# A change to a kernel

A Trainium2 kernel in raw Bass. Each change is traced through the code before it is run; then its result is given, and at the end why.

## The inputs

From the reference program:

~~~python
kernel_name = 'mk_gps_d1_gnn_r8_85d112'
~~~

The reference program's inputs, by name, type and shape:

~~~text
x: float32 [1250, 1024]
src: int32 [40000]
dst: int32 [40000]
L0_gnn_rms_w: float32 [1024]
L0_gnn_W_down: float32 [1024, 256]
L0_gnn_Wl: float32 [256, 256]
L0_gnn_Wr: float32 [256, 256]
L0_gnn_att: float32 [4, 64]
L0_gnn_W_up: float32 [256, 1024]
L0_mix_Wq: float32 [1024, 1024]
L0_mix_bq: float32 [1024]
L0_mix_Wk: float32 [1024, 1024]
L0_mix_bk: float32 [1024]
L0_mix_Wv: float32 [1024, 1024]
L0_mix_bv: float32 [1024]
L0_mix_Wo: float32 [1024, 1024]
L0_mix_bo: float32 [1024]
L0_ffn_gate_w: float32 [512, 1024]
L0_ffn_up_w: float32 [512, 1024]
L0_ffn_down_w: float32 [1024, 512]
L0_ffn_s_in: float32 [1]
L0_ffn_s_in_down: float32 [1]
~~~

## The kernel

This version passes the check below. Parts that the changes do not touch are left out, as marked.

~~~python
from contextlib import ExitStack
import concourse.bass as bass
from concourse import mybir
ALU = mybir.AluOpType
ACT = mybir.ActivationFunctionType
AX = mybir.AxisListType
F32 = mybir.dt.float32
I32 = mybir.dt.int32
BF16 = mybir.dt.bfloat16
F32R = mybir.dt.float32r
ds = bass.ds
N, D = 1250, 1024
E = 40000
HID, HEADS = 256, 4
DH = HID // HEADS
FF = 512
P = 128
# ... lines 18 to 23 stand in the diff
GP = 4
NPAIR = -(-(NT + NC - 1) // GP) * GP
NG = NPAIR // GP
PB = 3
XW = HID + HEADS
PANELS = D // P
TILES = [(0, 417), (417, 417), (834, 416)]
SLOTS = 5
# ... lines 32 to 34 left out
PAD_DST = 4000.0
# ... lines 36 to 38 left out
assert NC * C == N and NJ * PERJ + 1 == NG and NPAIR <= PB * P
class Tensors:
    pass
class Steps:
    def __init__(self, eng, sem):
        self.eng, self.sem, self.base, self.n = eng, sem, 0, 0
    def mark(self, ins):
        self.n += 1
        ins.then_inc(self.sem, 1)
        return self.base + self.n
    def wait(self, value=None):
        self.eng.wait_ge(self.sem, self.base + self.n if value is None else value)
    def do(self, ins):
        self.mark(ins)
        self.wait()
def allocate(nc, ctx):
    k = Tensors()
    def sb(name, shape, dt=F32):
        return ctx.enter_context(nc.sbuf_tensor(name, shape, dt))
    k.src_list = nc.dram_tensor("src_list", (ROWS, TE), I32, kind="Internal").ap()
    k.dst_list = nc.dram_tensor("dst_list", (ROWS, TE), I32, kind="Internal").ap()
    k.xl_rows = nc.dram_tensor("xl_rows", (N, XW), F32, kind="Internal").ap()
    k.local_rows = nc.dram_tensor("local_rows", (PB * P, TE), BF16, kind="Internal").ap()
    k.chunk_list = nc.dram_tensor("chunk_list", (PB, P), I32, kind="Internal").ap()
    k.xn_t = sb("xn_t", [P, KC, N])
# ... lines 64 to 66 left out
    parts = k.parts = sb("parts", [P, NC * 2 * HID])
    k.xr_parts = parts[0:C, :].bitcast(F32R).rearrange("p (c s w) -> p c s w", c=NC, s=2)
    k.sums = parts[:, 0:PB * P * EXTW].rearrange("p (i w) -> p i w", w=EXTW)
    k.xl_keep = sb("xl_keep", [C, NC, XW])
    k.self_score = sb("self_score", [C, NC, HEADS])
    k.src_idx = sb("src_idx", [P, PB * P], I32)
    k.dst_local = sb("dst_local", [P, PB * P])
    k.key_t = sb("key_t", [P, PB, TE])
    k.chunk_row = sb("chunk_row", [1, PB * P], I32)
    k.score = sb("score", [P, PB * P, HEADS])
# ... lines 77 to 83 left out
    k.w_tile = k.score[:, :, :].rearrange("p (a i) h -> p a (i h)", a=3)
    k.work = parts[:, PB * P * EXTW:PB * P * EXTW + 3 * 512].rearrange("p (a i) -> p a i", a=3)
    return k
def allocate_late(nc, ctx, k):
# ... lines 88 to 93 left out
    k.gnn_t = sb("gnn_t", [P, 2, N])
def prepare(nc, a, k):
    xn_t, big, ident, ident_b, xr_parts, xl_keep = k.xn_t, k.big, k.ident, k.ident_b, k.xr_parts, k.xl_keep
    self_score, src_idx, dst_local, key_t, chunk_row, att_b = k.self_score, k.src_idx, k.dst_local, k.key_t, k.chunk_row, k.att_b
    kv, bias_qkv, part_iota, src_list, dst_list, xl_rows = k.kv, k.bias_qkv, k.part_iota, k.src_list, k.dst_list, k.xl_rows
    local_rows, chunk_list, x_all = k.local_rows, k.chunk_list, k.x_all
    with ExitStack() as ctx:
        def S(name, shape, dt=F32):
            return ctx.enter_context(nc.sbuf_tensor(name, shape, dt))
        def ps(name, shape, dt=F32, ctx=ctx):
            return ctx.enter_context(nc.psum_tensor(name, shape, dt))
        def sem(name, ctx=ctx):
            return ctx.enter_context(nc.semaphore(name))
        wd = S("wd", [P, KC, HID])
        wlr = S("wlr", [P, 2, 2 * HID])
        rms_col = S("rms_col", [P, KC])
        ones = S("ones", [P, P])
        stats = S("stats", [C, NC, 2, 6])
        mean_var = S("mean_var", [C, NC, 2])
        sm = S("sm", [C, 8, NC])
        rstd = S("rstd", [C, NC])
        rn = S("rn", [C, NC])
        xd = S("xd", [C, HID])
        xd_t = S("xd_t", [P, 2, C])
        xr = S("xr", [C, 2, HID])
        prod = S("prod", [C, HID])
        att06 = S("att06", [P, HID])
# ... lines 121 to 129 stand in the diff
        chunk_of = S("chunk_of", [P, PB])
        chunk_125 = S("chunk_125", [P, PB])
        cmp9 = S("cmp9", [P, NC - 1])
        nine = S("nine", [P, NC - 1])
        tile_of = S("tile_of", [P, PB])
        tile_i = S("tile_i", [P, PB], I32)
        chunk_i = S("chunk_i", [P, PB], I32)
        rows_d = S("rows_d", [P, PB, TE], I32)
        rows_s = S("rows_s", [P, PB, TE], I32)
        rows_df = S("rows_df", [P, PB, TE])
        rows_sf = S("rows_sf", [P, PB, TE])
        local_t = S("local_t", [P, PB, TE])
        local_b = S("local_b", [P, PB, TE], BF16)
        valid = S("valid", [P, PB, TE])
        pad_i = S("pad_i", [1, 2, 512], I32)
        ps_t = ps("ps_t", [P, 2, 2, 512], ctx=ctx)
        ps_d = ps("ps_d", [P, 512], ctx=ctx)
# ... lines 147 to 152 stand in the diff
        s_list = sem("s_list", ctx)
        s_pad = sem("s_pad", ctx)
        s_dsti = sem("s_dsti", ctx)
        s_v = sem("s_v", ctx)
        s_a = sem("s_a", ctx)
        s_g = sem("s_g", ctx)
        s_sq = sem("s_sq", ctx)
        s_root = sem("s_root", ctx)
# ... lines 161 to 175 left out
        s_cnt = sem("s_cnt", ctx)
        s_cntp = sem("s_cntp", ctx)
        s_tile = sem("s_tile", ctx)
        s_rows = sem("s_rows", ctx)
        s_local = sem("s_local", ctx)
        s_lt = sem("s_lt", ctx)
        s_lst = sem("s_lst", ctx)
        s_crow = sem("s_crow", ctx)
# ... lines 184 to 190 stand in the diff
                sp.dma_start(wlr[:, :, 0:HID], a["L0_gnn_Wl"].rearrange("(k p) n -> p k n", p=P)).then_inc(s_w, 16)
                sp.dma_start(wlr[:, :, HID:], a["L0_gnn_Wr"].rearrange("(k p) n -> p k n", p=P)).then_inc(s_w, 16)
                sp.dma_start(rms_col[:, :], a["L0_gnn_rms_w"].rearrange("(k p) -> p k", p=P), allow_slow_non_contiguous=True).then_inc(s_w, 16)
# ... lines 194 to 206 stand in the diff
                sp.dma_start(chunk_row[:, :], chunk_list.rearrange("(a b) p -> a (b p)", a=1)).then_inc(s_crow, 16)
                sp.wait_ge(s_local, 1)
                sp.dma_start(local_rows.rearrange("(b p) t -> p b t", b=PB), local_b[:, :, :]).then_inc(s_crow, 16)
                for c in range(NC):
                    sp.wait_ge(s_rowx, c + 1)
# ... lines 212 to 224 stand in the diff
                nc.gpsimd.tensor_copy(ident_b[:, :], ident[:, :]).then_inc(s_const, 1)
                nc.gpsimd.memset(ones[:, :], 1.0).then_inc(s_const, 1)
                nc.gpsimd.iota(pair_iota[:, :], pattern=[[P, PB]], base=0, channel_multiplier=1,
                               allow_small_or_imprecise_dtypes=True).then_inc(s_const, 1)
                nc.gpsimd.iota(part_iota[:, :], pattern=[[1, 1]], base=0, channel_multiplier=1,
                               allow_small_or_imprecise_dtypes=True).then_inc(s_const, 1)
                nc.gpsimd.iota(nine[:, :], pattern=[[1, NC - 1]], base=1, channel_multiplier=0,
                               allow_small_or_imprecise_dtypes=True).then_inc(s_const, 1)
                nc.gpsimd.memset(kv[:, :, :], 0.0).then_inc(s_const, 1)
                pool.wait_ge(s_tile, 1)
                pool.wait_ge(s_list, 64)
                for b in range(PB):
                    for rows, lst in ((rows_d, dst_list), (rows_s, src_list)):
                        nc.gpsimd.indirect_dma_start(
                            out=rows[:, b, :], out_offset=None, in_=lst,
                            in_offset=bass.IndirectOffsetOnAxis(ap=tile_i[:, b:b + 1], axis=0)).then_inc(s_rows, 16)
                for c in range(NC):
                    pool.wait_ge(s_hi, c + 1)
                    nc.gpsimd.tensor_tensor(xr_parts[:, c, 1, :], xr[:, c % 2, :], xr_parts[:, c, 0, :].bitcast(F32),
                                            ALU.subtract).then_inc(s_parts, 1)
# ... lines 245 to 251 stand in the diff
                    if c >= 2:
                        pe.wait_ge(s_xt, c - 1)
                    for kk in range(KC):
                        t = pe.transpose(ps_t[:, c % 2, kk // 4, (kk % 4) * C:(kk % 4) * C + C],
                                         x_all[:, c, kk * P:(kk + 1) * P], ident[0:C, 0:C])
                    t.then_inc(s_tr, 1)
                transposes(0)
                for c in range(NC):
# ... lines 260 to 267 left out
                    for kk in range(KC):
                        t = pe.matmul(ps_d[0:C, 0:HID], xn_t[:, kk, C * c:C * c + C], wd[:, kk, :],
# ... lines 270 to 274 left out
                    for kk in range(2):
                        t = pe.transpose(ps_s[:, kk * C:(kk + 1) * C], xd[:, kk * P:(kk + 1) * P], ident[0:C, 0:C])
# ... lines 277 to 285 left out
                for i, t3 in enumerate((rows_sf, local_t)):
                    for b in range(PB):
                        t = pe.transpose(ps_t[:, i, 0, b * P:(b + 1) * P], t3[:, b, :], ident[:, :])
                t.then_inc(s_lt, 1)
            @block.scalar
            def _(act):
# ... lines 292 to 294 left out
                for c in range(NC):
                    act.wait_ge(s_tr, c + 1)
                    for h in range(2):
                        t = act.activation(xn_t[:, 4 * h:4 * h + 4, C * c:C * c + C],
                                           ps_t[:, c % 2, h, 0:4 * C].rearrange("p (k n) -> p k n", k=4), ACT.Copy)
# ... lines 300 to 305 left out
                    act.activation(xd[:, :], ps_d[0:C, 0:HID], ACT.Copy, scale=rn[:, c:c + 1]).then_inc(s_xd, 1)
# ... lines 307 to 309 left out
                    act.activation(xd_t[:, :, :], ps_s[:, 0:2 * C].rearrange("p (k n) -> p k n", k=2), ACT.Copy).then_inc(s_xdts, 1)
                    act.wait_ge(s_lr, c + 1)
                    if c >= 2:
                        act.wait_ge(s_rowx, c - 1)
                        act.wait_ge(s_parts, c - 1)
                    act.activation(xl_keep[:, c, 0:HID], ps_lr[0:C, 0:HID], ACT.Copy)
                    act.activation(xr[:, c % 2, :], ps_lr[0:C, HID:], ACT.Copy).then_inc(s_xlr, 1)
                    act.wait_ge(s_xlr, c + 1)
                    act.activation(xr_parts[:, c, 0, :], xr[:, c % 2, :], ACT.Copy).then_inc(s_hi, 1)
# ... lines 319 to 330 stand in the diff
                for kk in range(KC):
                    v.tensor_scalar(wd[:, kk, :], wd[:, kk, :], rms_col[:, kk:kk + 1], None, ALU.mult).then_inc(s_wd, 1)
                v.wait_ge(s_cntp, 1)
                v.wait_ge(s_const, 6)
                q.do(v.tensor_scalar(bounds[:, 0, :], ps_c[:, 0:NC - 1], 1.0 / TE, 63.5 / TE, ALU.mult, ALU.subtract))
                q.do(v.tensor_scalar(bounds[:, 1, :], bounds[:, 0, :], 12582912.0, 12582912.0, ALU.add, ALU.subtract))
                q.do(v.tensor_scalar(bounds[:, 0, :], bounds[:, 1, :], float(NT - 1), None, ALU.min))
                q.do(v.tensor_tensor(bounds[:, 1, :], bounds[:, 0, :], nine[:, :], ALU.add))
                for b in range(PB):
                    q.do(v.tensor_scalar(cmp9[:, :], bounds[:, 1, :], pair_iota[:, b:b + 1], None, ALU.is_le, ALU.add,
                                         accum_out=chunk_of[:, b:b + 1]))
                q.do(v.tensor_tensor(tile_of[:, :], pair_iota[:, :], chunk_of[:, :], ALU.subtract))
                q.do(v.tensor_scalar(tile_i[:, :], tile_of[:, :], float(ROWS - 1), None, ALU.min))
                v.sem_inc(s_tile, 1)
                q.do(v.tensor_copy(chunk_i[:, :], chunk_of[:, :]))
                v.sem_inc(s_tile, 1)
                q.do(v.tensor_scalar(chunk_125[:, :], chunk_of[:, :], float(C), None, ALU.mult))
                for c in range(NC):
                    v.wait_ge(s_x, 16 * NC)
                    for h in range(2):
                        q.mark(v.bn_stats(stats[:, c, h, :], x_all[:, c, h * 512:(h + 1) * 512]))
                q.wait()
                for c in range(NC):
                    q.mark(v.bn_aggr(mean_var[:, c, :], stats[:, c, :, :].rearrange("p a b -> p (a b)")))
                q.wait()
                def inv_root(i, dst):
                    v.sem_inc(s_sq, 1)
# ... lines 358 to 361 left out
                    q.do(v.tensor_scalar(sm[:, 7, :], sm[:, 6, :], -0.5, 1.5, ALU.mult, ALU.add))
                    q.do(v.tensor_tensor(dst, sm[:, 4, :], sm[:, 7, :], ALU.mult))
                q.do(v.tensor_scalar(sm[:, 0, :], mean_var[:, :, 1], 1e-5, None, ALU.add))
# ... lines 365 to 367 left out
                q.do(v.tensor_scalar(sm[:, 2, :], sm[:, 6, :], 1e-6, None, ALU.add))
                for c in range(2):
                    v.tensor_scalar(x_all[:, c, :], x_all[:, c, :], mean_var[:, c, 0:1], rstd[:, c:c + 1],
                                    ALU.subtract, ALU.mult).then_inc(s_norm, 1)
                inv_root(1, rn[:, :])
                v.sem_inc(s_rn, 1)
                for c in range(2, NC):
                    v.tensor_scalar(x_all[:, c, :], x_all[:, c, :], mean_var[:, c, 0:1], rstd[:, c:c + 1],
                                    ALU.subtract, ALU.mult).then_inc(s_norm, 1)
                v.wait_ge(s_rows, 16 * 6)
                q.mark(v.tensor_copy(rows_sf[:, :, :], rows_s[:, :, :]))
                q.do(v.tensor_copy(rows_df[:, :, :], rows_d[:, :, :]))
                for b in range(PB):
                    q.mark(v.tensor_scalar(local_t[:, b, :], rows_df[:, b, :], chunk_125[:, b:b + 1], None, ALU.subtract))
                q.wait()
                q.do(v.tensor_copy(local_b[:, :, :], local_t[:, :, :]))
                v.sem_inc(s_local, 2)
                q.do(v.tensor_scalar(valid[:, :, :], local_t[:, :, :], 0.0, None, ALU.is_ge))
                q.do(v.scalar_tensor_tensor(out=valid[:, :, :], in0=local_t[:, :, :], scalar=float(C), in1=valid[:, :, :],
                                            op0=ALU.is_lt, op1=ALU.mult))
                q.do(v.scalar_tensor_tensor(out=key_t[:, :, :], in0=rows_df[:, :, :], scalar=1.0, in1=valid[:, :, :],
                                            op0=ALU.add, op1=ALU.mult))
                for c in range(NC):
# ... lines 391 to 396 left out
                    v.sem_inc(s_rowx, 1)
# ... lines 398 to 407 left out
def score(nc, a, k):
# ... lines 409 to 416 left out
    BATCH = [(0, 4), (4, 4), (8, 2)]
    with ExitStack() as ctx:
# ... lines 419 to 422 left out
        def sem(name):
            return ctx.enter_context(nc.semaphore("score_" + name))
# ... lines 425 to 441 left out
        ps_t = ps("ps_t", [P, 512])
# ... lines 443 to 464 left out
        with nc.Block() as block:
            @block.sync
            def _(sp):
                def local(g, s, j):
                    sp.wait_ge(s_mt, g + 1)
                    sp.dma_start(local_bc[:, s % 2, :], local_flat[:, ds(g * (GP * TE), GP * TE)].to_broadcast([C, GP * TE])
                                 ).then_inc(s_loc[s % 2], 16)
                with sp.Fori(0, NJ) as j:
                    for s in range(PERJ):
                        local(j * PERJ + s, s, j)
                        if s == 0:
                            sp.wait_ge(s_mix, 6 * j + 3)
                            sp.dma_start(wk[:, :, :], wk_dram[:, :, ds(j * P, P)]).then_inc(s_wk, 16)
                        if s == 3:
                            sp.wait_ge(s_mix, 6 * j + 6)
                            sp.dma_start(wv[:, :, :], wv_dram[:, :, ds(j * P, P)]).then_inc(s_wv, 16)
                        if s == 5:
                            sp.wait_ge(s_wm, j + 1)
                            for i in range(3):
                                sp.dma_start(w_tile[:, i, :], w_rows[i][ds(j * P, P), :]).then_inc(s_wt, 16)
                for s in range(2):
                    local(NG - 1 + s, s, NJ)
            @block.gpsimd
            def _(pool):
                nc.gpsimd.memset(v_t[:, :], 0.0).then_inc(s_init, 1)
                nc.gpsimd.memset(k_rows[:, :, :], 0.0).then_inc(s_init, 1)
                def indices(j, half):
                    nc.gpsimd.tensor_copy(idx_now[:, half, :], src_idx[:, ds((2 * j + half) * (SLOTS * GP), SLOTS * GP)]
                                          ).then_inc(s_idx, 1)
                def gather(g, s, j):
                    pool.wait_ge(s_sc, g + 1)
                    pool.nop().then_inc(s_tick, 1)
                    if s == 4:
                        indices(j, 1)
                    if s == 9:
                        indices(j + 1, 0)
                    if s in (0, 5):
                        pool.wait_ge(s_idx, 2 * j + s // SLOTS + 1)
                        pool.nop().then_inc(s_tick, 1)
                    for q in range(GP):
                        nc.gpsimd.indirect_dma_start(
                            out=gath[:, s % SLOTS, q, :], out_offset=None, in_=xl_rows,
                            in_offset=bass.IndirectOffsetOnAxis(
                                ap=idx_now[:, s // SLOTS, (s % SLOTS) * GP + q:(s % SLOTS) * GP + q + 1], axis=0)
                        ).then_inc(s_gath[s % SLOTS], 16)
                indices(0, 0)
                with pool.Fori(0, NJ) as j:
                    for s in range(PERJ):
                        gather(j * PERJ + s, s, j)
                gather(NG - 1, 0, NJ)
            @block.tensor
            def _(pe):
                pe.sem_inc(s_xr, 2)
                pe.sem_inc(s_mix, 6)
                pe.sem_inc(s_t, 1)
# ... lines 520 to 533 left out
                def panel_slice(j, w, s, first_use, g):
                    cs = None
                    for m in range(MS * s, min(MS * s + MS, 3 * KC)):
                        tile, kk = m // KC, m % KC
                        use = first_use + tile
                        lo, width = TILES[tile]
# ... lines 540 to 548 left out
                def rows_of(j, i, src, batch):
                    lo, count = BATCH[batch]
# ... lines 551 to 588 left out
            def _(act):
                act.sem_inc(s_mfree, 2)
                act.sem_inc(s_vt, 1)
                act.sem_inc(s_tfree, 1)
# ... lines 593 to 596 left out
                def k_tile(j, tile):
                    width = TILES[tile][1]
                    act.wait_ge(s_mix, 6 * j + 7 + tile)
                    act.wait_ge(s_phi, 3 * j + tile + 1)
                    act.nop().then_inc(s_tick, 1)
                    act.activation(k_exp[:, 0:width], ps_m[:, tile % 2, 0:width], ACT.Exp, bias=bias_qkv[:, 1, ds(j, 1)])
                    act.activation(k_relu[:, 0:width], ps_m[:, tile % 2, 0:width], ACT.Relu,
                                   bias=bias_qkv[:, 1, ds(j, 1)]).then_inc(s_ke, 1)
                    act.wait_ge(s_ke, 3 * j + tile + 1)
                    act.sem_inc(s_mfree, 1)
                def v_tile(j, tile):
                    lo, width = TILES[tile]
                    act.wait_ge(s_mix, 6 * j + 10 + tile)
                    act.nop().then_inc(s_tick, 1)
                    act.activation(v_t[:, lo:lo + width], ps_m[:, (3 + tile) % 2, 0:width], ACT.Identity,
                                   bias=bias_qkv[:, 2, ds(j, 1)]).then_inc(s_vt, 1)
                    act.wait_ge(s_vt, 3 * j + tile + 2)
                    act.sem_inc(s_mfree, 1)
                def rows_copy(j, i, dst, batch):
                    lo, count = BATCH[batch]
# ... lines 617 to 619 left out
                def kv_copy(j):
                    act.wait_ge(s_t, 7 * j + 5)
                    act.nop().then_inc(s_tick, 1)
                    act.activation(kv[0:64, ds(j, 1), 0:64], ps_t[0:64, 0:64].unsqueeze(1), ACT.Copy)
                    act.activation(kv[64:P, ds(j, 1), 64:P], ps_t[64:P, 64:P].unsqueeze(1), ACT.Copy).then_inc(s_tfree, 1)
# ... lines 625 to 642 left out
            def _(v):
                v.sem_inc(s_mt, 2)
                v.sem_inc(s_z, 2)
                v.sem_inc(s_sc, 5)
                v.sem_inc(s_phi, 1)
                v.sem_inc(s_wm, 1)
                own = Steps(v, s_v)
                def mask(g, s, j):
                    v.wait_ge(s_loc[s % 2], 16 * (5 * j + s // 2 + 1))
                    v.wait_ge(s_xr, g + 1)
                    v.tensor_scalar(mask_t[:, s % 2, :], local_bc[:, s % 2, :], k.part_iota[0:C, :], None,
                                    ALU.is_equal).then_inc(s_mt, 1)
                def add(g, s, j):
# ... lines 656 to 659 left out
                    v.tensor_tensor(zb[:, u, :].rearrange("p (q d) -> p q d", q=GP), gath[:, s % SLOTS, :, 0:HID],
                                    ps_x[:, u, :, :].rearrange("p h (q d) -> p (h q) d", q=2), ALU.add).then_inc(s_z, 1)
                def reduce(g, s):
# ... lines 663 to 666 left out
                    v.tensor_tensor(k.score[:, ds(g * GP, GP), :], e16[:, :].rearrange("p (q h) -> p q h", q=GP),
                                    gath[:, s % SLOTS, :, HID:XW], ALU.add).then_inc(s_sc, 1)
                def phi(j, tile):
                    lo, width = TILES[tile]
# ... lines 671 to 673 left out
                    v.scalar_tensor_tensor(out=k_t[:, lo:lo + width], in0=k_exp[:, 0:width], scalar=1.0,
                                           in1=k_relu[:, 0:width], op0=ALU.min, op1=ALU.add).then_inc(s_phi, 1)
# ... lines 676 to 695 left out
def maxima(nc, a, k):
    key = k.key_t
    with ExitStack() as ctx:
# ... lines 699 to 702 left out
        def sem(name):
            return ctx.enter_context(nc.semaphore("max_" + name))
# ... lines 705 to 711 left out
        ends = sb("ends", [P, PB, 4, HEADS])
        rows = sb("rows", [HEADS, 4, PB * P])
        on = sb("on", [HEADS, 3, PB * P])
# ... lines 715 to 723 left out
        s_pad = sem("s_pad")
# ... lines 725 to 732 left out
        flat = lambda t: t.rearrange("p a b -> p (a b)")
        with nc.Block() as block:
            @block.gpsimd
            def _(pool):
                nc.gpsimd.memset(k.score[:, NPAIR:, :], 0.0).then_inc(s_pad, 1)
            @block.tensor
            def _(pe):
                pe.wait_ge(s_pad, 1)
                for b in range(PB):
                    for h in range(HEADS):
                        t = pe.transpose(ps_a[:, b, h * TE:(h + 1) * TE], k.score[:, b * P:(b + 1) * P, h], k.ident[:, :])
                t.then_inc(s_tr, 1)
                pe.wait_ge(s_ends, 1)
                for b in range(PB):
                    for i in range(4):
                        t = pe.transpose(ps_r[0:HEADS, i, b * P:(b + 1) * P], ends[:, b, i, :], k.ident[:, :])
                t.then_inc(s_tr, 1)
                pe.wait_ge(s_on, 1)
                for i in range(3):
                    for b in range(PB):
                        t = pe.transpose(ps_l[:, (i * PB + b) * HEADS:(i * PB + b + 1) * HEADS],
                                         on[:, i, b * P:(b + 1) * P], k.ident[0:HEADS, 0:HEADS])
                t.then_inc(s_tr, 1)
                pe.wait_ge(s_m, 1)
                for b in range(PB):
                    for h in range(HEADS):
                        lo = (b * HEADS + h) * TE
                        pe.transpose(ps_a[:, b, h * TE:(h + 1) * TE], top[:, lo:lo + TE], k.ident[:, :])
                    t = pe.transpose(ps_r[:, 0, b * P:(b + 1) * P], last_t[:, b, :], k.ident[:, :])
                t.then_inc(s_tr, 1)
            @block.scalar
            def _(act):
                act.wait_ge(s_tr, 1)
                act.activation(flat(peak_t[:, :, :]), flat(ps_a[:, :, :]), ACT.Copy).then_inc(s_cp, 1)
                act.wait_ge(s_tr, 2)
                act.activation(rows[:, :, :], ps_r[0:HEADS, :, 0:PB * P], ACT.Copy).then_inc(s_cp, 1)
                act.wait_ge(s_tr, 3)
                act.activation(back[:, :, :, :].rearrange("p a b c -> p (a b c)"), ps_l[:, 0:3 * PB * HEADS], ACT.Copy).then_inc(s_cp, 1)
                act.wait_ge(s_tr, 4)
                act.activation(last[:, :], ps_r[:, 0, 0:PB * P], ACT.Copy).then_inc(s_cp, 1)
                act.wait_ge(s_diff, 1)
                act.activation(k.sums[:, :, 0:HEADS], diff[:, :, :], ACT.Exp).then_inc(s_exp, 1)
                act.wait_ge(s_exp, 1)
            @block.vector
            def _(v):
# ... lines 778 to 791 left out
                q.wait()
# ... lines 793 to 803 left out
                q.wait()
                v.sem_inc(s_ends, 1)
# ... lines 806 to 823 left out
                v.sem_inc(s_on, 1)
                v.wait_ge(s_cp, 3)
                for i in range(2):
# ... lines 827 to 831 left out
                    q.wait()
# ... lines 833 to 835 left out
                v.sem_inc(s_m, 1)
# ... lines 837 to 843 left out
                q.wait()
                v.sem_inc(s_diff, 1)
# ... lines 846 to 855 left out
        q.do(v.tensor_reduce(amax, blocks(x), AX.X, ALU.max, apply_absolute_value=True))
# ... lines 857 to 880 left out
def aggregate(nc, a, k, s_late):
# ... lines 882 to 887 left out
    with ExitStack() as ctx:
# ... lines 889 to 892 left out
        def sem(name):
            return ctx.enter_context(nc.semaphore("agg_" + name))
# ... lines 895 to 937 left out
        with nc.Block() as block:
            @block.sync
            def _(sp):
                with sp.Fori(0, NJ) as j:
                    sp.wait_ge(s_mix, 8 * j + 4)
                    sp.dma_start(wq[:, :, :], wq_dram[:, :, ds(j * P, P)]).then_inc(s_wq, 16)
                    sp.wait_ge(s_xq, 3 * j + 3)
                    for i in range(3):
                        sp.dma_start(k.w_tile[:, i, :], w_rows[i][ds(j * P, P), :]).then_inc(s_wt, 16)
                sp.wait_ge(s_mix, 8 * NJ + 8)
                sp.dma_start(k.wo[:, :, :], a["L0_mix_Wo"].rearrange("(k p) o -> p k o", p=P)).then_inc(s_late, 16)
            @block.gpsimd
            def _(pool):
                nc.gpsimd.iota(node_iota[:, :], pattern=[[1, C]], base=0, channel_multiplier=0,
                               allow_small_or_imprecise_dtypes=True).then_inc(s_const, 1)
                nc.gpsimd.memset(zeros, 0.0).then_inc(s_const, 1)
                pool.wait_ge(s_wm, 1)
                nc.gpsimd.partition_all_reduce(k.w_scale[:, 0, :], k.w_scale[:, 1, :], P,
                                               bass.bass_isa.ReduceOp.max).then_inc(s_all, 1)
# ... lines 957 to 959 left out
                def gather(g, s, j):
                    pool.wait_ge(s_agg, g + 1)
                    pool.nop().then_inc(s_tick, 1)
# ... lines 963 to 966 left out
                    if s in (0, 5):
                        pool.wait_ge(s_idx, 2 * j + s // SLOTS + 1)
                        pool.nop().then_inc(s_tick, 1)
                    for q in range(GP):
                        nc.gpsimd.indirect_dma_start(
                            out=gath[:, s % SLOTS, q, :], out_offset=None, in_=k.xl_rows,
                            in_offset=bass.IndirectOffsetOnAxis(
# ... lines 974 to 989 left out
            def _(pe):
                pe.sem_inc(s_agg, SLOTS)
                pe.sem_inc(s_mix, 8)
# ... lines 993 to 1012 left out
                def attention(j, tile):
                    lo, width = TILES[tile]
# ... lines 1015 to 1018 left out
                def panel_slice(j, s):
                    cs = None
                    for m in range(MS * s, min(MS * s + MS, 3 * KC)):
                        tile, kk = m // KC, m % KC
                        lo, width = TILES[tile]
# ... lines 1024 to 1035 left out
                def weights_t(j, use, tiles):
                    pe.wait_ge(s_mfree, 8 * j + use + 1)
                    pe.wait_ge(s_xq, 3 * j + 3 + tiles[-1] + 1)
                    bank = ps_m[:, use % 2, :].bitcast(BF16).rearrange("p (b f) -> p b f", f=P)
# ... lines 1040 to 1072 left out
            def _(act):
                act.sem_inc(s_mfree, 2)
                def q_tile(j, tile):
                    lo, width = TILES[tile]
# ... lines 1077 to 1079 left out
                    act.nop().then_inc(s_tick, 1)
                    act.activation(q_exp[:, 0:width], ps_m[:, use % 2, 0:width], ACT.Exp, bias=k.bias_qkv[:, 0, ds(j, 1)])
                    act.activation(q_t[:, lo:lo + width], ps_m[:, use % 2, 0:width], ACT.Relu,
                                   bias=k.bias_qkv[:, 0, ds(j, 1)]).then_inc(s_qe, 1)
                    act.wait_ge(s_qe, 3 * j + tile + 1)
                    act.sem_inc(s_mfree, 1)
                def attention_copy(j, tile):
                    lo, width = TILES[tile]
                    use = A_USE[tile]
                    act.wait_ge(s_mix, 8 * j + 9 + use)
                    act.nop().then_inc(s_tick, 1)
                    act.activation(attn_t[:, ds(j * N + lo, width)], ps_m[:, use % 2, 0:width], ACT.Copy
                                   ).then_inc(s_mfree, 1)
                def weights_copy(j, use):
                    act.wait_ge(s_mix, 8 * j + 9 + use)
                    act.nop().then_inc(s_tick, 1)
                    bank = ps_m[:, use % 2, :].bitcast(BF16)
# ... lines 1097 to 1108 left out
                with act.Fori(0, NJ) as j:
                    act.wait_ge(s_mix, 8 * j + 7)
                    act.nop().then_inc(s_tick, 1)
                    act.activation(kv_now[:, :].unsqueeze(1), k.kv[:, ds(j + 1, 1), :], ACT.Copy).then_inc(s_kvn, 1)
# ... lines 1113 to 1128 left out
            def _(v):
                v.sem_inc(s_phi, 1)
                v.sem_inc(s_xq, 3)
                own = Steps(v, s_v)
                own.do(v.tensor_reduce(k.w_scale[:, 1, :], k.w_max[:, :, :].rearrange("p j i -> p i j"), AX.X, ALU.max))
                v.sem_inc(s_wm, 1)
# ... lines 1135 to 1141 left out
                def weigh(g, s, j):
# ... lines 1143 to 1148 left out
                    for q in range(GP):
                        v.tensor_scalar(hot[:, slot, q, :], node_iota[:, :], k.dst_local[:, ds(g * GP + q, 1)], None,
                                        ALU.is_equal).then_inc(s_ready, 1)
                def phi(j, tile):
                    lo, width = TILES[tile]
                    v.wait_ge(s_qe, 3 * j + tile + 1)
                    v.scalar_tensor_tensor(out=q_t[:, lo:lo + width], in0=q_exp[:, 0:width], scalar=1.0,
                                           in1=q_t[:, lo:lo + width], op0=ALU.min, op1=ALU.add).then_inc(s_phi, 1)
                start = own.n
                with v.Fori(0, NJ) as j:
                    own.base, own.n = j * (3 * Quantiser.STEPS) + start, 0
                    for s in range(PERJ):
# ... lines 1161 to 1168 left out
                        if s in (2, 5, 8):
# ... lines 1170 to 1173 left out
                            v.sem_inc(s_xq, 1)
# ... lines 1175 to 1185 left out
                v.sem_inc(s_den, 1)
# ... lines 1187 to 1193 left out
                v.sem_inc(s_own, 1)
                for c in range(NC):
# ... lines 1196 to 1202 left out
                    v.tensor_tensor(gnn[:, u, :], gnn[:, u, :], own_part[:, u, :], ALU.add).then_inc(s_gnn, 1)
def finish(nc, a, k, out, s_late):
    attn_t, gnn_t, ident_b = k.big, k.gnn_t, k.ident_b
    with ExitStack() as ctx:
# ... lines 1207 to 1210 left out
        def sem(name):
            return ctx.enter_context(nc.semaphore("fin_" + name))
# ... lines 1213 to 1258 left out
        with nc.Block() as block:
            @block.sync
            def _(sp):
                def load(c):
                    sp.dma_start(x_in[:, c % 2, :], a["x"][C * c:C * c + C, :]).then_inc(s_x[c % 2], 16)
                load(0)
                sp.dma_start(bo[:, :], a["L0_mix_bo"].rearrange("(a f) -> a f", a=1).to_broadcast([C, D])).then_inc(s_w, 16)
                sp.dma_start(w_up[:, :, :], a["L0_gnn_W_up"].rearrange("(k p) o -> p k o", p=P)).then_inc(s_w, 16)
                for i, name in enumerate(("L0_ffn_s_in", "L0_ffn_s_in_down")):
                    sp.dma_start(fs[:, i:i + 1], a[name].rearrange("(a f) -> a f", a=1).to_broadcast([P, 1])).then_inc(s_w, 16)
                load(1)
                for c in range(NC):
                    if c + 2 < NC:
                        sp.wait_ge(s_xb, c + 1)
                        load(c + 2)
                    if c >= 2:
                        sp.wait_ge(s_out, c - 1)
                        sp.dma_start(out[C * (c - 2):C * (c - 1), :], y[:, c % 2, :]).then_inc(s_st[c % 2], 16)
                for c in (NC - 2, NC - 1):
                    sp.wait_ge(s_out, c + 1)
                    sp.dma_start(out[C * c:C * (c + 1), :], y[:, c % 2, :]).then_inc(s_st[c % 2], 16)
                for i in range(2):
                    sp.wait_ge(s_st[i], 16 * (NC // 2))
            @block.gpsimd
            def _(pool):
                pool.wait_ge(s_w, 64)
                for c in range(NC + 2):
                    if c < NC:
                        pool.wait_ge(s_x[c % 2], 16 * (c // 2 + 1))
                        if c >= 2:
                            pool.wait_ge(s_x1, c - 1)
                        nc.gpsimd.tensor_tensor(x_bo[:, c % 2, :], x_in[:, c % 2, :], bo[:, :], ALU.add).then_inc(s_xb, 1)
                    if c >= 2:
                        b = c - 2
                        pool.wait_ge(s_t, b + 1)
                        nc.gpsimd.tensor_tensor(y[:, b % 2, :], y[:, b % 2, :], x1[:, b % 3, :], ALU.add).then_inc(s_out, 1)
            @block.tensor
            def _(pe):
# ... lines 1297 to 1344 left out
            def _(act):
                for c in range(NC + 2):
                    if c < NC:
                        act.wait_ge(s_sq, c + 1)
                        act.activation(root[:, 1:2], root[:, 0:1], ACT.Sqrt).then_inc(s_root, 1)
                    if 1 <= c <= NC:
                        b = c - 1
                        act.wait_ge(s_tx, b + 1)
                        if b:
                            act.wait_ge(s_g, b)
                        act.activation(xq_t[:, :, :], ps_tx[:, :, 0:C], ACT.Copy).then_inc(s_xqt, 1)
                        act.wait_ge(s_g, b + 1)
                        if b:
                            act.wait_ge(s_hid, b)
                        act.activation(e[:, :], ps_g[0:C, 0, :], ACT.Silu, scale=fs[0:C, 5:6]).then_inc(s_e, 1)
                    if c >= 2:
                        b = c - 2
                        act.wait_ge(s_th, b + 1)
                        if b:
                            act.wait_ge(s_dn, b)
                        act.activation(hq_t[:, :, :], ps_th[:, 0:FF // P, 0:C], ACT.Copy).then_inc(s_hqt, 1)
                        act.wait_ge(s_dn, b + 1)
                        if b >= 2:
                            act.wait_ge(s_st[b % 2], 16 * (b // 2))
                        act.activation(y[:, b % 2, :], ps_dn[0:C, :, :].rearrange("p a b -> p (a b)"), ACT.Copy,
                                       scale=fs[0:C, 7:8]).then_inc(s_t, 1)
            @block.vector
            def _(v):
# ... lines 1373 to 1379 left out
                for c in range(NC + 1):
                    if c < NC:
# ... lines 1382 to 1391 left out
                        own.wait()
                        own.do(v.bn_aggr(mv[:, :], stats[:, :, :].rearrange("p a b -> p (a b)")))
                        own.do(v.tensor_scalar(root[:, 0:1], mv[:, 1:2], 1e-5, None, ALU.add))
                        v.sem_inc(s_sq, 1)
# ... lines 1396 to 1406 left out
                        v.sem_inc(s_xq, 1)
                    if c >= 1:
# ... lines 1409 to 1412 left out
                        v.sem_inc(s_hid, 1)
# ... lines 1414 to 1417 left out
                        v.sem_inc(s_hq, 1)
# ... lines 1419 to 1442 left out
~~~

## The check

Each version is built for the chip and then run in the instruction-level simulator with its race detector on. The run must end, and the outputs must be finite and agree with the reference within bounds. A version can fail by a data race, a semaphore race, a deadlock, NaN or inf, wrong values, a read of memory that it has not written, or a refusal by the build. The simulator fills memory that was never written with NaN and refuses most reads of bytes that still belong to an earlier tile.

## Change 1, to the kernel above

~~~diff
--- before.py
+++ after.py
@@ -18,6 +18,7 @@
 KC = D // P
 C = 125
 NC = N // C
+EC = E // C
 TE = 128
 NT = -(-E // TE)
 ROWS = NT + 3
@@ -121,9 +122,26 @@
         att_raw = S("att_raw", [P, HID])
         zsum = S("zsum", [C, HID])
         zred = S("zred", [C, HEADS])
-        dst_i = S("dst_i", [C, E // C], I32)
-        dst_f = S("dst_f", [C, E // C])
-        scratch = S("scratch", [C, E // C])
+        o = Tensors()
+        o.dst_i = S("dst_i", [C, EC], I32)
+        o.src_i = S("src_i", [C, EC], I32)
+        o.next_i = S("next_i", [C, EC], I32)
+        o.dst_f = S("dst_f", [C, EC])
+        o.next_f = S("next_f", [C, EC])
+        o.bad = S("bad", [C, 1])
+        o.unsorted = S("unsorted", [P, 1], I32)
+        o.pos_i = S("pos_i", [C, EC], I32)
+        o.pos_now = S("pos_now", [C, 1], I32)
+        o.val_now = S("val_now", [C, 2], I32)
+        o.node_row = k.score[0:C, :, :].rearrange("p i h -> p (i h)")[:, 0:N]
+        o.pos_f = k.key_t[0:C, :, :].rearrange("p a b -> p (a b)")[:, 0:EC]
+        o.count = k.parts[0:C, 0:N]
+        o.base = k.parts[0:C, N:2 * N]
+        o.first = k.parts[0:C, 2 * N:3 * N]
+        o.hit = k.parts[0:C, 3 * N:4 * N]
+        o.before = S("before", [C, C])
+        o.one_c = S("one_c", [C, P])
+        scratch = S("scratch", [C, EC])
         counts = S("counts", [C, NC - 1])
         bounds = S("bounds", [P, 2, NC - 1])
         pair_iota = S("pair_iota", [P, PB])
@@ -147,6 +165,20 @@
         ps_s = ps("ps_s", [P, 512], ctx=ctx)
         ps_lr = ps("ps_lr", [P, 512], ctx=ctx)
         ps_c = ps("ps_c", [P, 512], ctx=ctx)
+        banks = [ps_t[0:C, 0, 0, :], ps_t[0:C, 0, 1, :], ps_t[0:C, 1, 0, :], ps_t[0:C, 1, 1, :], ps_d[0:C, :], ps_s[0:C, :]]
+        o_ps = banks[0:3], banks[3:6]
+        s_src = sem("s_src", ctx)
+        s_ocon = sem("s_ocon", ctx)
+        s_bad = sem("s_bad", ctx)
+        s_sum = sem("s_sum", ctx)
+        s_flag = sem("s_flag", ctx)
+        s_hist = sem("s_hist", ctx)
+        s_base = sem("s_base", ctx)
+        s_pos = sem("s_pos", ctx)
+        s_now = sem("s_now", ctx)
+        s_scat = sem("s_scat", ctx)
+        s_ov = sem("s_ov", ctx)
+        s_tick0 = sem("s_tick0", ctx)
         s_w = sem("s_w", ctx)
         s_x = sem("s_x", ctx)
         s_const = sem("s_const", ctx)
@@ -184,7 +216,15 @@
         with nc.Block() as block:
             @block.sync
             def _(sp):
-                sp.dma_start(dst_i[:, :], a["dst"].rearrange("(p t) -> p t", p=C)).then_inc(s_dsti, 16)
+                dst1 = a["dst"].rearrange("(a e) -> a e", a=1)
+                sp.dma_start(o.dst_i[:, :], a["dst"].rearrange("(p t) -> p t", p=C)).then_inc(s_dsti, 16)
+                sp.dma_start(o.next_i[0:C - 1, :], a["dst"][1:E - EC + 1].rearrange("(p t) -> p t", t=EC)).then_inc(s_dsti, 16)
+                sp.dma_start(o.next_i[C - 1:C, 0:EC - 1], dst1[:, E - EC + 1:E]).then_inc(s_dsti, 16)
+                sp.dma_start(o.next_i[C - 1:C, EC - 1:EC], dst1[:, E - 1:E]).then_inc(s_dsti, 16)
+                sp.dma_start(o.src_i[:, :], a["src"].rearrange("(p t) -> p t", p=C)).then_inc(s_src, 16)
+                for lst, name in ((src_list, "src"), (dst_list, "dst")):
+                    flat = lst.rearrange("r t -> (r t)")
+                    sp.dma_start(flat[0:E].rearrange("(p t) -> p t", p=C), a[name].rearrange("(p t) -> p t", p=C)).then_inc(s_list, 16)
                 for c in range(NC):
                     sp.dma_start(x_all[:, c, :], a["x"][C * c:C * c + C, :]).then_inc(s_x, 16)
                 sp.dma_start(wd[:, :, :], a["L0_gnn_W_down"].rearrange("(k p) n -> p k n", p=P)).then_inc(s_w, 16)
@@ -194,13 +234,99 @@
                 sp.dma_start(att_raw[:, :], a["L0_gnn_att"].rearrange("(a h) d -> a (h d)", a=1).to_broadcast([P, HID])).then_inc(s_w, 16)
                 for i, name in enumerate(("L0_mix_bq", "L0_mix_bk", "L0_mix_bv")):
                     sp.dma_start(bias_qkv[:, i, :], a[name].rearrange("(k p) -> p k", p=P), allow_slow_non_contiguous=True).then_inc(s_w, 16)
-                for lst, name in ((src_list, "src"), (dst_list, "dst")):
-                    flat = lst.rearrange("r t -> (r t)")
-                    sp.dma_start(flat[0:E].rearrange("(p t) -> p t", p=C), a[name].rearrange("(p t) -> p t", p=C)).then_inc(s_list, 16)
                 sp.wait_ge(s_pad, 2)
                 for i, lst in enumerate((src_list, dst_list)):
                     flat = lst.rearrange("(a r) t -> a (r t)", a=1)
                     sp.dma_start(flat[:, E:ROWS * TE], pad_i[:, i, 0:ROWS * TE - E]).then_inc(s_list, 16)
+            @block.gpsimd
+            def _(pool):
+                g = Steps(pool, s_now)
+                nc.gpsimd.memset(pad_i[:, 0, :], 0).then_inc(s_pad, 1)
+                nc.gpsimd.memset(pad_i[:, 1, :], int(PAD_DST)).then_inc(s_pad, 1)
+                nc.gpsimd.memset(o.one_c[:, :], 1.0).then_inc(s_ocon, 1)
+                pool.wait_ge(s_flag, 1)
+                with pool.If(pool.value_load(o.unsorted[0:1, 0:1]) > 0):
+                    nc.gpsimd.iota(o.node_row, pattern=[[1, N]], base=0, channel_multiplier=0,
+                                   allow_small_or_imprecise_dtypes=True).then_inc(s_ocon, 1)
+                    nc.gpsimd.memset(o.before[:, :], 1.0).then_inc(s_ocon, 1)
+                    pool.wait_ge(s_ocon, 3)
+                    nc.gpsimd.affine_select(out=o.before[:, :], in_=o.before[:, :], compare_op=ALU.is_gt, fill=0.0, base=0,
+                                            pattern=[[1, C]], channel_multiplier=-1).then_inc(s_ocon, 1)
+                    pool.wait_ge(s_pos, 1)
+                    pool.wait_ge(s_src, 16)
+                    pool.wait_ge(s_list, 64)
+                    with pool.Fori(0, EC) as t:
+                        g.base, g.n = 3 * t, 0
+                        g.mark(nc.gpsimd.tensor_copy(o.pos_now[:, :], o.pos_i[:, ds(t, 1)]))
+                        g.mark(nc.gpsimd.tensor_copy(o.val_now[:, 0:1], o.src_i[:, ds(t, 1)]))
+                        g.do(nc.gpsimd.tensor_copy(o.val_now[:, 1:2], o.dst_i[:, ds(t, 1)]))
+                        pool.nop().then_inc(s_tick0, 1)
+                        for i, lst in enumerate((src_list, dst_list)):
+                            nc.gpsimd.indirect_dma_start(
+                                out=lst.rearrange("r (t a) -> (r t) a", a=1),
+                                out_offset=bass.IndirectOffsetOnAxis(ap=o.pos_now[:, 0:1], axis=0),
+                                in_=o.val_now[:, i:i + 1], in_offset=None).then_inc(s_scat, 16)
+                        pool.wait_ge(s_scat, 32 * t + 32)
+            @block.tensor
+            def _(pe):
+                pe.wait_ge(s_ocon, 1)
+                pe.wait_ge(s_bad, 1)
+                pe.matmul(ps_c[:, 0:1], o.one_c[:, :], o.bad[:, :], start=True, stop=True).then_inc(s_sum, 1)
+                pe.wait_ge(s_flag, 1)
+                with pe.If(pe.value_load(o.unsorted[0:1, 0:1]) > 0):
+                    pe.wait_ge(s_ocon, 4)
+                    pe.wait_ge(s_hist, 1)
+                    for bank, lhs in enumerate((o.before, o.one_c)):
+                        for i, (lo, width) in enumerate(TILES):
+                            m = pe.matmul(o_ps[bank][i][:, 0:width], lhs[:, 0:C], o.count[:, lo:lo + width], start=True, stop=True)
+                    m.then_inc(s_base, 1)
+            @block.vector
+            def _(v):
+                q = Steps(v, s_ov)
+                v.wait_ge(s_dsti, 64)
+                q.mark(v.tensor_copy(o.dst_f[:, :], o.dst_i[:, :]))
+                q.do(v.tensor_copy(o.next_f[:, :], o.next_i[:, :]))
+                q.do(v.tensor_tensor(scratch[:, :], o.next_f[:, :], o.dst_f[:, :], ALU.is_lt))
+                v.tensor_reduce(o.bad[:, :], scratch[:, :], AX.X, ALU.add).then_inc(s_bad, 1)
+                v.wait_ge(s_sum, 1)
+                v.wait_ge(s_bad, 1)
+                v.tensor_copy(o.unsorted[:, :], ps_c[:, 0:1]).then_inc(s_flag, 1)
+                for c in range(NC - 1):
+                    q.do(v.tensor_scalar(scratch[:, :], o.dst_f[:, :], float(C * (c + 1)), None, ALU.is_lt, ALU.add,
+                                         accum_out=counts[:, c:c + 1]))
+                v.wait_ge(s_flag, 1)
+                with v.If(v.value_load(o.unsorted[0:1, 0:1]) > 0):
+                    v.wait_ge(s_ocon, 4)
+                    q.do(v.memset(o.count, 0.0))
+                    start = q.n
+                    with v.Fori(0, EC) as t:
+                        q.base, q.n = t + start, 0
+                        q.do(v.scalar_tensor_tensor(out=o.count, in0=o.node_row, scalar=o.dst_f[:, ds(t, 1)], in1=o.count,
+                                                    op0=ALU.is_equal, op1=ALU.add))
+                    q.base, q.n = start + EC, 0
+                    v.sem_inc(s_hist, 1)
+                    v.wait_ge(s_base, 1)
+                    q.do(v.memset(o.hit, 0.0))
+                    for i, (lo, width) in enumerate(TILES):
+                        q.mark(v.tensor_copy(o.base[:, lo:lo + width], o_ps[1][i][:, 0:width]))
+                    q.wait()
+                    q.do(v.tensor_tensor_scan(o.first, o.base, o.hit, 0.0, ALU.add, ALU.add))
+                    q.do(v.tensor_tensor(o.first, o.first, o.base, ALU.subtract))
+                    for i, (lo, width) in enumerate(TILES):
+                        q.mark(v.tensor_tensor(o.base[:, lo:lo + width], o.first[:, lo:lo + width], o_ps[0][i][:, 0:width], ALU.add))
+                    q.wait()
+                    start = q.base + q.n
+                    with v.Fori(0, EC) as t:
+                        q.base, q.n = 3 * t + start, 0
+                        q.do(v.scalar_tensor_tensor(out=o.hit, in0=o.node_row, scalar=o.dst_f[:, ds(t, 1)], in1=o.base,
+                                                    op0=ALU.is_equal, op1=ALU.mult))
+                        q.do(v.tensor_reduce(o.pos_f[:, ds(t, 1)], o.hit, AX.X, ALU.add))
+                        q.do(v.scalar_tensor_tensor(out=o.base, in0=o.node_row, scalar=o.dst_f[:, ds(t, 1)], in1=o.base,
+                                                    op0=ALU.is_equal, op1=ALU.add))
+                    v.tensor_copy(o.pos_i[:, :], o.pos_f).then_inc(s_pos, 1)
+        with nc.Block() as block:
+            @block.sync
+            def _(sp):
                 sp.wait_ge(s_tile, 2)
                 sp.dma_start(chunk_list.rearrange("b p -> p b"), chunk_i[:, :], allow_slow_non_contiguous=True).then_inc(s_crow, 16)
                 sp.wait_ge(s_crow, 16)
@@ -212,13 +338,12 @@
                     sp.dma_start(xl_rows[C * c:C * c + C, :], xl_keep[:, c, :]).then_inc(s_store[c % 2], 16)
                 sp.wait_ge(s_crow, 48)
                 sp.wait_ge(s_list, 64)
+                sp.wait_ge(s_src, 16)
                 for i in range(2):
                     sp.wait_ge(s_store[i], 16 * (NC // 2))
             @block.gpsimd
             def _(pool):
                 g = Steps(pool, s_g)
-                nc.gpsimd.memset(pad_i[:, 0, :], 0).then_inc(s_pad, 1)
-                nc.gpsimd.memset(pad_i[:, 1, :], int(PAD_DST)).then_inc(s_pad, 1)
                 g.do(nc.gpsimd.memset(ident[:, :], 0.0))
                 g.do(nc.gpsimd.affine_select(out=ident[:, :], in_=ident[:, :], compare_op=ALU.not_equal, fill=1.0,
                                              base=0, pattern=[[-1, P]], channel_multiplier=1))
@@ -245,7 +370,6 @@
             @block.tensor
             def _(pe):
                 pe.wait_ge(s_const, 6)
-                pe.wait_ge(s_cnt, 1)
                 pe.matmul(ps_c[:, 0:NC - 1], ones[0:C, :], counts[:, :], start=True, stop=True).then_inc(s_cntp, 1)
                 def transposes(c):
                     pe.wait_ge(s_norm, c + 1)
@@ -319,12 +443,6 @@
             @block.vector
             def _(v):
                 q = Steps(v, s_v)
-                v.wait_ge(s_dsti, 16)
-                q.do(v.tensor_copy(dst_f[:, :], dst_i[:, :]))
-                for c in range(NC - 1):
-                    q.do(v.tensor_scalar(scratch[:, :], dst_f[:, :], float(C * (c + 1)), None, ALU.is_lt, ALU.add,
-                                         accum_out=counts[:, c:c + 1]))
-                v.sem_inc(s_cnt, 1)
                 v.wait_ge(s_w, 16 * 8)
                 v.tensor_scalar(att_b[:, :], att_raw[:, :], (1.0 - SLOPE) / 2, None, ALU.mult)
                 q.do(v.tensor_scalar(att06[:, :], att_raw[:, :], (1.0 + SLOPE) / 2, None, ALU.mult))
~~~

### Trace

1. Hunks in order.
 - `EC = E // C` = 320.
 - Tensors: the `o.*` tiles, views on `k.score`, `k.key_t` and `k.parts`, and `scratch` now [C, EC].
 - `banks`/`o_ps`, six views of the existing PSUM tensors, plus twelve semaphores.
 - Sync: four loads on `s_dsti`, one on `s_src`, list copies moved forward.
 - Pads end a new first block. It also holds Pool, PE and Vector bodies, each with an `If` on `o.unsorted`, and then a second block opens.
 - Second-block SP gains `sp.wait_ge(s_src, 16)`; Pool loses the pad memsets.
 - PE loses `pe.wait_ge(s_cnt, 1)`; Vector loses the count code and its `s_cnt` increment.

2. View sizes. `k.score` holds 3*128*4 = 1536 floats, at least N = 1250. `k.key_t` holds 3*128 = 384, at least 320. `k.parts` holds 10*512 = 5120, and `4 * N` = 5000. The four slices are disjoint, and all views fit.

3. Space. `src_i`, `next_i`, `next_f` and `pos_i` add 1280 bytes each, `before` 500, `one_c` 512 and the small ones a few tens: about 6.2 KB. The total cannot be formed, since allocation lines are left out. PSUM gains no tensor: `ps_t` is four banks, and `ps_d`, `ps_s`, `ps_lr`, `ps_c` make eight. Each `o_ps` view starts at a bank boundary and 417 columns is under 512, the limit of one bank per matmul output.

4. Loads. `a["dst"][1:E - EC + 1]` has 39680 = 124*320 elements and fills partitions 0..123. `dst1[:, 39681:40000]` has 319, filling partition 124 columns 0..318. The last element fills column 319. Every byte of `next_i` is written. With `dst_i`, that is 4*16 = 64, and `v.wait_ge(s_dsti, 64)` asks for the full sum, so no partial count can satisfy it. The last edge is compared with itself, and `is_lt` gives 0.

5. Flag path. Vector: copies reach `s_ov` 2, compare 3, then the reduce increments `s_bad`. PE waits for `s_ocon` 1 and `s_bad` 1. Can another increment meet `s_ocon` 1? The iota and `before` memset stand after `pool.wait_ge(s_flag, 1)`, and `s_flag` follows the PE matmul, so only the `one_c` memset can. The matmul contracts C = 125 rows into [128, 1]; Vector waits `s_sum` and then reads PSUM. No PE write to `ps_c` is open then. `o.unsorted[0:1, 0:1]` is read by three engines, each after `s_flag` 1, Vector included through `v.wait_ge(s_flag, 1)`. Is `scratch` overwritten while the reduce reads it? `v.wait_ge(s_bad, 1)` precedes the count loop.

6. Counts. Nine `q.do` calls take `s_ov` from 3 to 12, each waited. All of `counts` is complete before Vector leaves the block. The only printed reader is the second-block matmul. Does the removed `s_cnt` wait leave it unordered? The producer now lies in an earlier block and its last `q.do` is waited. The same kernel relies on block ends between phases: `score` reads `k.src_idx`, `xl_rows` and others with fresh semaphores. `ones` is still covered by `pe.wait_ge(s_const, 6)`. The printed `s_cnt` wait and increment leave together, so no printed wait is stranded.

7. If the edges are sorted, all three branches are skipped. Does any later wait need an increment made inside a branch? `s_ocon` 4, `s_hist`, `s_base`, `s_pos` and `s_scat` are waited only within branches. `s_src` is incremented outside, by the load. `s_list` gets two copies and two pads, 64, outside the branches; `sp.wait_ge(s_pad, 2)` is met by the Pool memsets that now precede any Pool wait. No hang there.

8. Unsorted branch, Vector counts. Memset makes `s_ov` 13; `start` = 13. Trip t waits t+14: 14 first, 174 at t = 160, 333 last. Then base is 333: the `hit` memset 334, copies 337, scan 338, subtract 339, adds 342. The second loop waits 3t+343..345, ending at 1302. Every dependent pair has a wait, which matters since the Trainium skill's VectorE page says the drain does not make same-engine read-after-write safe. `pos_i` is written after 1302 and marks `s_pos`.

9. Algorithm. `count[p, n]` counts node n in row p. In `before[k, m]` the affine value is m - k, kept where above 0, so the product gives edges from rows below m. `o_ps[1]` holds column totals, the scan minus the total gives the exclusive start, and adding `o_ps[0]` gives each row's start. Each edge reads its position and then increments it, so positions are a permutation of 0..39999, exact in fp32. The scan reads two SBUF tensors, both from partition 0, and each PSUM add has one PSUM input.

10. PE in the branch. It waits `s_ocon` 4 and `s_hist` 1, and the last of six matmuls increments `s_base`. PE matmuls complete in order, so all six have landed when Vector passes `v.wait_ge(s_base, 1)`. Pool's branch waits `s_pos`, which depends on Vector and PE but not on later Pool work, after Pool has raised `s_ocon` to 4. No cycle.

11. Pool loop. The three copies give `s_now` 3t+1..3t+3, waited at 3t+3. The scatters add 32, and `pool.wait_ge(s_scat, 32 * t + 32)` needs both: 32, 5152 at t = 160, 10240 last. Next-trip copies into `pos_now` and `val_now` therefore follow both DMAs. Are the original list copies still landing beneath the scatter? `pool.wait_ge(s_list, 64)` completes them. Indices within a DMA are distinct by step 9, as the DMA page demands for scatters. The pads start at E, above all positions.

12. Outstanding DMAs cross the block boundary: `x_all`, weights, the lists if sorted. Readers keep their waits: `v.wait_ge(s_x, 16 * NC)`, `s_w`, and Pool's `s_list` 64 before the indirect reads. `src_i`, unread when sorted, is closed by SP's `s_src` wait before its storage is released.

13. Second-block reuse. `xr_parts`, `key_t` and PSUM banks are rewritten after the first block; its PSUM reads end with waited Vector steps. Vector's `Steps` on `s_v` now starts lower, which affects only absolute waits on `s_v`; none is printed. Remaining doubts are builder ones: a register load on PE and a loop inside a conditional. Nothing printed forbids either.

14. Weighing. No fault was reached. The riskiest new access is the scatter into `src_list`/`dst_list`, closed by `s_list` 64 before and `s_scat` after. The next is the PE read of `counts`, ordered by the waited `q.do` and the block end. The forecast is a pass, with some doubt left for the build of the conditionals and the total SBUF space.

Verdict before the run: it passes the check (chance of passing: 82 in 100).

### Result

The version passed the check.

## Why change 1 passed

A near version failed with a semaphore race:

~~~text
SemaphoreRace: The program ends on core 0 but no engine of the core is ordered after these semaphore increments. Wait for each on core 0 before the program ends (a plain Pool drain also waits for Pool's own DMAs):
  semaphore $101 s_src: SP (I-56) (incremented it to 16)
~~~

From that version to this one:

~~~diff
--- before.py
+++ after.py
@@ -339,4 +339,5 @@
                 sp.wait_ge(s_crow, 48)
                 sp.wait_ge(s_list, 64)
+                sp.wait_ge(s_src, 16)
                 for i in range(2):
                     sp.wait_ge(s_store[i], 16 * (NC // 2))
~~~

The easiest place to break is the source load: `sp.dma_start(o.src_i[:, :], ...).then_inc(s_src, 16)` runs on every path. Its first wait, `pool.wait_ge(s_src, 16)`, stands inside `with pool.If(pool.value_load(o.unsorted[0:1, 0:1]) > 0)`. When `dst` is already sorted, `bad` sums to 0, Pool skips that body, and nothing there orders any engine after the load.

The near version differs only by lacking SP's `sp.wait_ge(s_src, 16)`. Its message names exactly this increment: `s_src`, "SP (I-56) (incremented it to 16)", with no engine ordered after it at program end. The added wait runs unconditionally in the second block. It asks for the load's whole 16, which the Trainium skill's DMA page gives as the only value meaning that all data has landed.

The deciding rule, that some engine must be ordered after a DMA's increment before the program ends, comes from the message. The path condition comes from the code.

The other first-block semaphores named here do not share the gap; `s_dsti` and `s_list` are older than the change. `s_dsti` 64, `s_bad`, `s_sum` and `s_flag` are waited outside the conditionals. `s_list` 64 is waited by SP in the second block. `s_scat` is incremented and waited in the same branch. `s_tick0` has no printed wait, but only Pool's own `nop` inside the branch increments it, so the sorted path never raises it.

On a chip. No chip run of this version is shown, and a pass in the simulator leaves that open.

The trace in hindsight. The forecast was right. Step 12 decided it: it says `src_i` is "unread when sorted" and is closed by SP's `s_src` wait. It argued from storage release; the message adds the program-end rule. Step 7 had found that `s_src` is incremented outside the branches. Step 14 ranked the scatter as riskiest and left the near fault out of its ranking. Recounted: `s_dsti` 64, `s_ov` 333, 342 and 1302, `s_scat` 10240. Step 3's unformed space total and step 13's builder doubts about the conditionals are settled: the build accepted them. The near message implies that the run likely skipped the unsorted branch, so the code of steps 8 to 11 was likely not run.

To carry over. When a change issues a DMA on every path but its consumer's wait sits inside a runtime conditional, check that some engine also waits for the DMA's full count on the path that skips the body, before the program ends.
